# A change to a kernel

A Trainium2 kernel in raw Bass. Each change is traced through the code before it is run; then its result is given, and at the end why.

## The inputs

From the reference program:

~~~python
kernel_name = 'mk_seq_preln_d1_jaxref_r4_56402a'
_drawn_inputs = setup_inputs
def setup_inputs(seed: int=0):
    np.random.seed(seed)
    _w = jnp.asarray
    def _L0_attn_setup():
        import jax, jax.numpy as jnp
        import numpy as np
        EMBED_DIM = 512
        NUM_HEADS = 32
        HEAD_DIM = EMBED_DIM // NUM_HEADS
        BATCH = 2
        SEQ_LEN = 512
        key = jax.random.key(seed)
        ks = jax.random.split(key, 5)
        scale = 1.0 / np.sqrt(EMBED_DIM)
        x = jax.random.normal(ks[0], (BATCH, SEQ_LEN, EMBED_DIM), dtype=jnp.float32)
        Wq = jax.random.normal(ks[1], (EMBED_DIM, EMBED_DIM), dtype=jnp.float32) * scale
        Wk = jax.random.normal(ks[2], (EMBED_DIM, EMBED_DIM), dtype=jnp.float32) * scale
        Wv = jax.random.normal(ks[3], (EMBED_DIM, EMBED_DIM), dtype=jnp.float32) * scale
        Wo = jax.random.normal(ks[4], (EMBED_DIM, EMBED_DIM), dtype=jnp.float32) * scale
        return {'x': x, 'Wq': Wq, 'Wk': Wk, 'Wv': Wv, 'Wo': Wo}
    _L0_attn_in = _L0_attn_setup()
    def _L0_ffn_setup():
        import jax, jax.numpy as jnp
        import numpy as np
        HIDDEN = 512
        INTER = 1376
        LUT_SIZE = 16
        def _ghost_linear(x, idx, lut):
            w = lut[idx]
            return jnp.einsum('bsh,oh->bso', x, w)
        key = jax.random.key(seed)
        k_x, k_lut, k_g, k_u, k_d = jax.random.split(key, 5)
        x = jax.random.normal(k_x, (2, 1024, HIDDEN), dtype=jnp.float32)
        lut = jax.random.normal(k_lut, (LUT_SIZE,), dtype=jnp.float32) * 0.02
        gate_idx = jax.random.randint(k_g, (INTER, HIDDEN), 0, LUT_SIZE, dtype=jnp.int32)
        up_idx = jax.random.randint(k_u, (INTER, HIDDEN), 0, LUT_SIZE, dtype=jnp.int32)
        down_idx = jax.random.randint(k_d, (HIDDEN, INTER), 0, LUT_SIZE, dtype=jnp.int32)
        return {'x': x, 'lut': lut, 'gate_idx': gate_idx, 'up_idx': up_idx, 'down_idx': down_idx}
    _L0_ffn_in = _L0_ffn_setup()
    _d = {'L0_attn_x': _L0_attn_in['x'], 'L0_attn_Wq': _L0_attn_in['Wq'], 'L0_attn_Wk': _L0_attn_in['Wk'], 'L0_attn_Wv': _L0_attn_in['Wv'], 'L0_attn_Wo': _L0_attn_in['Wo'], 'L0_ffn_lut': _L0_ffn_in['lut'], 'L0_ffn_gate_idx': _L0_ffn_in['gate_idx'], 'L0_ffn_up_idx': _L0_ffn_in['up_idx'], 'L0_ffn_down_idx': _L0_ffn_in['down_idx']}
    _x0 = _d['L0_attn_x']
    _d['L0_attn_x'] = jax.random.normal(jax.random.fold_in(jax.random.key(seed), 1), (2, 2048, 512), dtype=_x0.dtype)
    del _x0
    return _d
def setup_inputs(seed=0):
    import zlib
    import numpy as np
    out = dict(_drawn_inputs(seed))
    spreads = {}
    factors = {}
    for name, (base, spread) in spreads.items():
        noise = np.random.default_rng([zlib.crc32(name.encode()), seed]).standard_normal(out[name].shape)
        drawn = base * np.exp(spread * noise) if base else spread * noise
        out[name] = jnp.asarray(drawn.astype(out[name].dtype))
    for name, factor in factors.items():
        out[name] = (out[name] * factor).astype(out[name].dtype)
    return out
~~~

## The kernel

This version passes the check below. Parts that the changes do not touch are left out, as marked.

~~~python
from contextlib import ExitStack
import concourse.bass as bass
from concourse import mybir
from concourse.alu_op_type import AluOpType as ALU
ACT = mybir.ActivationFunctionType
AX_X = mybir.AxisListType.X
F32 = mybir.dt.float32
F32R = mybir.dt.float32r
I16 = mybir.dt.int16
U16 = mybir.dt.uint16
I32 = mybir.dt.int32
U8 = mybir.dt.uint8
P = 128
EPS = 1e-5
KIB = 1024
def preln_attention_ghost_ffn(nc, x_in, wq_in, wk_in, wv_in, wo_in, lut_in, gate_in, up_in, down_in, out):
    B, S, D = x_in.shape
    I = gate_in.shape[0]
    LUT = lut_in.shape[0]
    K = D // P
    T = 4
    BT = T * P
    NG = B * S // BT
    GB = S // BT
    C = -(-I // P)
    HALF = LUT // 2
    HIGH_BIT = 3
    SCALE = 1.0 / float((D // 32) ** 0.5)
    def rows(c):
        return min(P, I - c * P)
    U = 3 * C
    NARROW = [slice(0, 1), slice(1, 2), slice(2, 4), slice(4, 6), slice(6, 8), slice(8, C)]
    MIRROR_ITEM = 2
    assert (D, K, C, NG, GB, LUT) == (512, 4, 11, 8, 4, 16)
    xb_dram = x_in.rearrange("b s d -> (b s) d").rearrange("(n p t) d -> n p t d", p=P, t=T)
    ob_dram = out.rearrange("b s d -> (b s) d").rearrange("(n p t) d -> n p t d", p=P, t=T)
    ctx = ExitStack()
    with ctx:
        base = 16512
        def at(name, kib, shape, dt):
            return nc.alloc_sbuf_tensor_at(name, shape, dt, offset=base + int(kib * KIB))
        def sem(name):
            return ctx.enter_context(nc.semaphore(name))
        w_at = [12 * c + (8 if c >= 4 else 0) for c in range(C)]
        w_hi = [at(f"w_hi{c}", w_at[c], [P, 3, D], F32R) for c in range(C)]
        w_lo = [at(f"w_lo{c}", w_at[c] + 6, [P, 3, D], F32R) for c in range(C)]
        x2t_hi = at("x2t_hi", 140, [P, K, BT], F32R)
        x2t_lo = at("x2t_lo", 148, [P, K, BT], F32R)
        m_hi = at("m_hi", 156, [P, K, D], F32R)
        m_lo = at("m_lo", 164, [P, K, D], F32R)
        x1 = [at("x1a", 48, [P, T, D], F32), at("x1b", 188, [P, T, D], F32)]
        h_hi = [at(f"h_hi{i}", 172 + 4 * i, [P, BT], F32R) for i in range(2)]
        h_lo = [at(f"h_lo{i}", 174 + 4 * i, [P, BT], F32R) for i in range(2)]
        h_gate = at("h_gate", 180, [P, BT], F32)
        h_full = at("h_full", 182, [P, BT], F32)
# ... lines 56 to 64 left out
        h_back = ([(at(f"h_back_hi{i}", 140 + 2 * i, [P, BT], F32R), at(f"h_back_lo{i}", 148 + 2 * i, [P, BT], F32R))
                   for i in range(4)] + [(h_hi[0], h_lo[0]), (h_hi[1], h_lo[1])]
                  + [(at("h_back_hi6", 180, [P, BT], F32R), at("h_back_lo6", 182, [P, BT], F32R))])
        xn_first = at("xn_first", 172, [P, T, D], F32)
# ... lines 69 to 87 left out
        picked = [at("picked0", 188, [P, D], F32), at("picked1", 190, [P, D], F32)]
        part = [at(f"part{i}", kib, [P, D], F32) for i, kib in enumerate((192, 194, 196, 198, 205.75))]
        high_bit = [at(f"high_bit{i}", 203 + i / 2, [P, D], U8) for i in range(2)]
        bit_mask = [at(f"bit_mask{i}", 200 + i / 2, [P, D], U8) for i in range(3)]
# ... lines 92 to 108 left out
        bank = [ctx.enter_context(nc.psum_tensor(f"bank{i}", [P, D], F32)) for i in range(8)]
        idx_dram = nc.dram_tensor("idx_scratch", (U, P, D), U8).ap()
        gate_dram = nc.dram_tensor("gate_scratch", (I, D), U16).ap()
        up_dram = nc.dram_tensor("up_scratch", (I, D), U16).ap()
        down_dram = nc.dram_tensor("down_scratch", (D, C * P), U16).ap()
        m_dram = nc.dram_tensor("m_scratch", (B, 2, P, K * D), F32).ap()
        h_dram = nc.dram_tensor("h_scratch", (C, 2, P, BT), F32).ap()
        second_dram = nc.dram_tensor("second_scratch", (P, T, D), F32).ap()
        x_planes_dram = nc.dram_tensor("x_planes_scratch", (T, 2 * P, D), U16).ap()
        x2_planes_dram = nc.dram_tensor("x2_planes_scratch", (T, 2 * P, D), U16).ap()
# ... lines 119 to 148 left out
        raw_o_loaded = [sem(f"raw_o_loaded{k}") for k in range(K)]
        raw_v_loaded = [sem(f"raw_v_loaded{k}") for k in range(K)]
        raw_hi_done = sem("raw_hi_done")
        raw_lo_done = sem("raw_lo_done")
        product_done = sem("product_done")
        product_hi = sem("product_hi")
        product_lo = sem("product_lo")
        smax_done = sem("smax_done")
        sbias_done = sem("sbias_done")
        sexp_done = sem("sexp_done")
        srec_done = sem("srec_done")
        m_stored = sem("m_stored")
        m_loaded = sem("m_loaded")
        x_loaded = [sem(f"x_loaded{i}") for i in range(2)]
        last_stored = sem("last_stored")
        x_split = sem("x_split")
        x_planes_stored = sem("x_planes_stored")
        x_planes_turned = [sem(f"x_planes_turned{i}") for i in range(2)]
        x_joined = sem("x_joined")
        x2_split = sem("x2_split")
        x2_planes_stored = [sem(f"x2_planes_stored{t}") for t in range(T)]
        x2_planes_turned = [sem(f"x2_planes_turned{t}") for t in range(T)]
        x2_joined = sem("x2_joined")
        out_stored = [sem(f"out_stored{i}") for i in range(2)]
        ln1_stats = sem("ln1_stats")
        ln1_done = sem("ln1_done")
        xt_turned = sem("xt_turned")
        xt_hi_done = sem("xt_hi_done")
        xt_lo_done = sem("xt_lo_done")
        second_loaded = sem("second_loaded")
        second_stored = sem("second_stored")
# ... lines 180 to 195 left out
        down_done = sem("down_done")
        last_down_done = sem("last_down_done")
        y_added = sem("y_added")
        GRAM, PROD, SCORE, TURN_V, MIX, FOLD = "gram", "prod", "score", "turn_v", "mix", "fold"
        groups = [(GRAM, 0), (GRAM, 1), (PROD, 0), (PROD, 1), (SCORE, 0), (SCORE, 1),
                  (TURN_V, 0), (MIX, 0), (FOLD, 0), (MIX, 1), (FOLD, 1)]
        number = {g: q for q, g in enumerate(groups)}
        LAST_ITEM = K * len(groups)
        WK, WQ, WO, WV = range(4)
        raws = [wk_in, wq_in]
        split_into = {WK: wa, WQ: wb, WO: wa}
        def raw_of(w, k):
            return raw_o[k] if w == WO else raw[(K * w + k) % 2]
        def product_bank(n):
            q = n // K
            return bank[4 * (q % 2 if q < number[(MIX, 1)] else 0) + n % K]
        def result_of(n):
            (name, b), m = groups[n // K], n % K
            if name == TURN_V:
                return [a[:, :, m * P:(m + 1) * P] for a in wb]
            pair = {GRAM: mat_x[b], SCORE: mat_x[b], PROD: mat_y[b], MIX: mat_y[b],
                    FOLD: (m_hi, m_lo) if b == 0 else mat_x[1]}[name]
            first = gram_first(m) if name == GRAM else 0
            return [a[:, m, first:] for a in pair]
        def as_result(n, tile):
            name, m = groups[n // K][0], n % K
            if name == TURN_V:
                return tile[:].rearrange("p (k d) -> p k d", k=K)
            return tile[:, gram_first(m):] if name == GRAM else tile[:]
        def gram_first(m):
            return P * min(m, K - 2)
        def is_score(n):
            return groups[n // K][0] == SCORE
        LEAVES = [1, 0, 3, 2, 5, 6, 7]
        LEAVES_AHEAD = 5
        OWN_LEAF = 4
        M_01, M_23, M_45, M_67, M_RY, M_WX = range(6)
        MERGES = 6
        def merge_count(u, which):
            return MERGES * u + which + 1
        def leaf_count(u, j):
            return len(LEAVES) * u + LEAVES.index(j) + 1
        def tile_of(u, j):
            one, five = (0, 4) if u % 2 == 0 else (4, 0)
            return picked[u % 2] if j == 0 else part[{1: one, 2: 1, 3: 2, 4: 3, 5: five, 6: one, 7: 2}[j]]
        def make_leaf(eng, u, j):
            eng.wait_ge(high_made, u + 1)
            if u and j in (1, 2, 3, 5):
                eng.wait_ge(merged, merge_count(u - 1, {1: M_45, 2: M_RY, 3: M_67, 5: M_WX}[j]))
            if u and j == 4:
                eng.wait_ge(picked_done, u)
            if j in (6, 7):
                eng.wait_ge(merged, merge_count(u, {6: M_01, 7: M_23}[j]))
            if j == 0 and u >= 2:
                eng.wait_ge(w_lo_done, u - 1)
            return tile_of(u, j)[:], high_bit[u % 2][:], lut_step[:, j:j + 1], lut[:, j:j + 1]
        timeline = []
        SETTLES = [(0, slice(0, 1)), (0, slice(1, T))] + [(g, slice(0, T)) for g in range(1, NG)]
        def settle(s):
            timeline.extend([("stats_mean", s), ("stats_var", s), ("rstd", s)])
        def normalised(n):
            timeline.extend([("norm", n), ("norm_low", n)])
        STRAIGHT = len(idx_in)
# ... lines 259 to 262 left out
        def index_steps(place):
            timeline.extend(("narrow", part_) for part_, at_ in enumerate(narrow_at) if at_ == place)
            timeline.extend(("idx_turn", u) for u, at_ in enumerate(turn_at) if at_ == place)
            timeline.extend(("idx", u) for u, at_ in enumerate(store_at) if at_ == place)
        MIRROR_AT = T * NG - 4
        AHEAD = 2
# ... lines 269 to 339 left out
        def prepare(b, kind, i):
            if kind == "T":
                timeline.extend([("turn", (b, i)), ("turn_high", (b, i)), ("turn_low", (b, i))])
            elif kind == "A":
                timeline.extend([("attend", (b, i)), ("add", (b, i))])
                if i == T - 1:
                    timeline.extend([("stats2", b), ("shift2", b), ("ln2", b)])
            elif kind == "X":
                timeline.extend([("x2", (b, i)), ("x2_high", (b, i)), ("x2_low", (b, i))])
# ... lines 349 to 370 left out
        ACT_LOOKS = (
# ... lines 372 to 378 left out
        DVE_LOOKS = (
# ... lines 380 to 387 left out
        def with_looks(counts, steps):
            for k, entry in enumerate(timeline):
                for _ in range(int(counts[k], 36) if k < len(counts) else 0):
                    next(steps)
                yield entry
            assert next(steps, None) is None
        pair_count = {item: i + 1 for i, item in enumerate(pair_order)}
        PAIRS = len(pair_order)
        second_down_count = {c: C + i + 1 for i, c in enumerate(second_down_order)}
        assert PAIRS == 2 * C and sorted(second_down_order) == list(range(C))
        ALTERNATE_FROM = pair_order.index((0, 5))
        assert all(b == 0 for b, c in pair_order[:ALTERNATE_FROM])
        def pair_bank(item):
            i = pair_count[item] - 1
            return bank[4:6] if i < ALTERNATE_FROM or (i - ALTERNATE_FROM) % 2 else bank[6:8]
        def same_before(item):
            i = pair_count[item] - 1
            if i <= ALTERNATE_FROM:
                return i if i < ALTERNATE_FROM else 0
            return i - 1 if i > ALTERNATE_FROM + 1 else ALTERNATE_FROM
        def back_slot(c):
            return c if c < 7 else c - 3
        def scale_of(g):
            return (rstd_kept[g], shift_kept[g]) if g < 2 else (rstd[g % 2], shift[g % 2])
        def times_stored(u):
            return 16 * (u // len(idx_wide) + 1)
# ... lines 414 to 428 left out
            def next(self):
                return None if self.last else Block(self.j, self.off + 1)
            def count(self, per, i):
                return per * self.n + (i + 1)
            def xt(self, t):
                return xt_second[t % 2] if self.second else xt
            def x2_bank(self, k):
                return bank[4 + k if self.first else 6 + k % 2]
        one_block = [Block(0, n) for n in range(3)]
        PREPARATION = {1: ["stats1"], 2: ["ln1", ("split", 0)], 3: [("split", 1), ("join", 0)],
                       4: [("split", 2), ("join", 1), ("attend", 0)], 5: [("split", 3), ("join", 2), ("attend", 1)],
                       6: [("join", 3), ("attend", 2)], 7: [("attend", 3), "stats2", "ln2", "split2"], 9: ["join2"]}
        def preparation(b, c):
            return [] if b.last else PREPARATION.get(c, [])
        def turned_count(b, t):
            return T * (b.n - 3) + t + 1
        def halves_of(tile):
            return tile.bitcast(U16).rearrange("p (d h) -> p h d", h=2)
        def m_count(b):
            return 32 if b.third else 32 * (b.n - 2)
        def norm_count(b, second):
            return NG + 2 if b.first else 2 * b.n + (9 if second else 8)
        def every_block(run):
            for n in range(2, NG):
                run(Block(0, n))
        blk = ctx.enter_context(nc.Block())
        @blk.sync
        def _(sp):
# ... lines 457 to 471 left out
            def load_raw(w, k):
                r = K * w + k
                if r >= 2:
                    sp.wait_ge(raw_lo_done, r - 1)
                sp.dma_start(raw[r % 2][:], raws[w][k * P:(k + 1) * P, :]).then_inc(raw_loaded[r % 2], 16)
            def load_gram(g):
                if g == 0:
                    for t in range(T):
                        sp.dma_start(xg[0][:, t, :], xb_dram[0][:, t, :]).then_inc(xg_first_loaded[t], 16)
                    return
                sp.dma_start(xg[g][:], xb_dram[g]).then_inc(xg_loaded[g], 16)
# ... lines 483 to 494 left out
                        for k in range(K):
                            sp.dma_start(raw_o[k][:], wo_in[k * P:(k + 1) * P, :]).then_inc(raw_o_loaded[k], 16)
                        sp.wait_ge(xg_normed, T * 7)
                        for k in range(K):
                            sp.dma_start(raw_v[k][:], wv_in[k * P:(k + 1) * P, :]).then_inc(raw_v_loaded[k], 16)
            sp.wait_ge(raw_lo_done, K * WV)
            sp.dma_start(x1[0][:], xb_dram[0]).then_inc(x_loaded[0], 16)
            def flat(tile):
                return tile[:].rearrange("p k d -> p (k d)").bitcast(F32)
            def load_x(b):
                sp.dma_start(x1[b.home][:], xb_dram[b.n]).then_inc(x_loaded[b.home], 16)
            def store(b):
                if b.last:
                    for t in range(T):
                        sp.wait_ge(y_added, b.count(T, t))
                        sp.dma_start(ob_dram[b.n][:, t, :], x1[b.home][:, t, :]).then_inc(last_stored, 16)
                    return
                sp.wait_ge(y_added, b.count(T, T - 1))
                sp.dma_start(ob_dram[b.n], x1[b.home][:]).then_inc(out_stored[b.home], 16)
            def reload_x(b):
                sp.wait_ge(out_stored[b.home], 16 * (b.j + (b.off - 2) // 2 if b.off % 2 == 0 else b.loads))
                load_x(b)
            def load_m(b):
                if not b.third:
                    sp.wait_ge(attn_done, T * b.n)
                    sp.wait_ge(x2_joined, T * (b.n - 3))
                for i, half in enumerate((m_hi, m_lo)):
                    sp.dma_start(flat(half), m_dram[0 if b.third else 1, i]).then_inc(m_loaded, 16)
            def turn_planes(b):
                def by_half(dram):
                    return dram.rearrange("(h p) d -> p h d", h=2)
# ... lines 526 to 538 left out
            def load_h(c):
                slot = back_slot(c)
                for i, half in enumerate(h_back[slot]):
                    sp.dma_start(half[:].bitcast(F32), h_dram[c, i]).then_inc(h_loaded[slot], 16)
# ... lines 543 to 573 left out
            sp.wait_ge(second_stored, 16)
            sp.dma_start(x1[0][:], second_dram).then_inc(second_back, 16)
            for c in range(7, C - 1):
                sp.wait_ge(down_done, second_down_count[c - 3])
                load_h(c)
            store(second)
            reload_x(Block(0, 3))
            for n in range(2, NG):
                b = Block(0, n)
                if not b.last:
                    turn_planes(b.next())
                store(b)
                if n + 2 < NG:
                    reload_x(Block(0, n + 2))
                    load_m(Block(0, n + 2))
            sp.wait_ge(out_stored[0], 16 * (NG // 2))
            sp.wait_ge(out_stored[1], 16 * (NG // 2 - 1))
            sp.wait_ge(last_stored, 16 * T)
        @blk.gpsimd
        def _(pool):
            pool.dma_start(lut[:], lut_in.rearrange("(a n) -> a n", a=1).to_broadcast([P, LUT])).then_inc(lut_loaded, 16)
            pool.memset(ident[:], 0.0).then_inc(const_made, 1)
            pool.wait_ge(const_made, 1)
            pool.affine_select(out=ident[:], in_=ident[:], compare_op=ALU.not_equal, fill=1.0, base=0,
                               pattern=[[-1, P]], channel_multiplier=1).then_inc(const_made, 1)
            pool.memset(power[:], -0.5).then_inc(power_made, 1)
            pool.wait_ge(power_made, 1)
            def narrow(part_):
                run, done = NARROW[part_], idx_narrowed[part_]
                span = slice(run.start * P, min(run.stop * P, I))
                for src, dst in ((gate_in, gate_dram), (up_in, up_dram)):
                    pool.dma_start(dst[span, :], src[span, :]).then_inc(done, 16)
                pool.dma_start(down_dram[:, span], down_in[:, span]).then_inc(done, 16)
                if run.stop == C:
                    pool.dma_start(down_dram[:, I:C * P], down_in[:, 0:C * P - I]).then_inc(done, 16)
            def store_idx(u):
                slot = u % len(idx_wide)
                pool.wait_ge(idx_turned[slot], times_stored(u))
                dst = idx_in[u][:] if u < STRAIGHT else idx_dram[u]
                pool.dma_start(dst, idx_wide[slot][:]).then_inc(idx_stored[slot], 16)
            def low(out_, whole, high):
                return pool.tensor_tensor(out_, whole, high.bitcast(F32), ALU.subtract)
            def root(n, scale, tiles=slice(0, T)):
                pool.wait_ge(var_made, n)
                pool.tensor_tensor(scale[:, tiles], var[:, tiles], power[:, tiles], ALU.pow).then_inc(rstd_made, 1)
            for stage, arg in timeline:
                if stage == "narrow":
                    narrow(arg)
                if stage == "idx":
                    store_idx(arg)
                if stage == "rstd":
                    g, tiles = SETTLES[arg]
                    root(arg + 1, scale_of(g)[0], tiles)
                if stage in ("stats1", "stats2"):
                    second = stage == "stats2"
                    root(norm_count(one_block[arg], second), rstd[second])
            def ffn(b):
                for c in range(C):
                    n = rows(c)
                    if c < C - 1:
                        pool.wait_ge(h_hi_done, b.count(C, c))
                        low(h_lo[c % 2][0:n, :], h_whole[c % 2][0:n, :], h_hi[c % 2][0:n, :]).then_inc(h_lo_done, 1)
                    for step in preparation(b, c):
                        if step in ("stats1", "stats2"):
                            second = step == "stats2"
                            root(norm_count(b.next(), second), rstd[second])
            every_block(ffn)
        @blk.scalar
        def _(act):
            def fetch_idx(u):
                act.wait_ge(idx_stored[u % len(idx_wide)], times_stored(u))
                act.dma_start(idx_in[u % 3][:], idx_dram[u]).then_inc(idx_back[u % 3], 16)
            def load_gram(g):
                if g >= 4:
                    act.wait_ge(xg_normed, T * (g - 3))
                act.dma_start(xg[g % 4][:], xb_dram[g]).then_inc(xg_loaded[g % 4], 16)
            def make_leaves(u, some):
                if u == 0:
                    act.wait_ge(step_made, 1)
                for j in some:
                    tile, high, step, entry = make_leaf(act, u, j)
                    act.activation(tile, high, ACT.Identity, bias=entry, scale=step).then_inc(leaf_made, 1)
                    yield
            def weight_high(u):
# ... lines 658 to 666 left out
                if u == 30:
                    act.wait_ge(second_stored, 16)
                act.copy(w_hi[c][:, kind, :], picked[u % 2][:]).then_inc(w_hi_done, 1)
            def look_up():
                yield from make_leaves(0, LEAVES[:LEAVES_AHEAD])
                for u in range(U):
                    yield from make_leaves(u, LEAVES[LEAVES_AHEAD:])
                    if u + 1 < U:
                        yield from make_leaves(u + 1, LEAVES[:LEAVES_AHEAD])
                    act.wait_ge(picked_done, u + 1)
                    if u + 3 < U:
                        fetch_idx(u + 3)
                        yield
                    weight_high(u)
                    yield
            def turn_first(step):
                b = one_block[0]
                if step == "x2":
                    act.wait_ge(product_done, K * (number[(MIX, 1)] + 1))
                    for k in range(K):
                        x2_high(b, k)
                elif step[0] == "ln1":
                    if step[1] == 0:
                        for u in range(U - len(idx_wide), U):
                            act.wait_ge(idx_stored[u % len(idx_wide)], times_stored(u))
                    normalise(b, 0, [step[1]])
# ... lines 693 to 707 left out
            def x_high(b, t):
                act.wait_ge(xt_turned, b.count(T, t))
                if b.first and t == 0:
                    act.wait_ge(raw_lo_done, K * WV)
                elif b.second:
                    if t >= 2:
                        act.wait_ge(attn_done, b.count(T, t - 2))
                elif b.third and t == 0:
                    act.wait_ge(down_done, second_down_count[C - 1])
                else:
                    act.wait_ge(attn_done, b.count(T, t - 1))
                act.copy(b.xt(t)[0][:].rearrange("p k s -> p (k s)"), bank[6][:]).then_inc(xt_hi_done, 1)
            def x2_high(b, k):
                act.wait_ge(x2_turned, b.count(K, k))
                if b.third and k == 0:
                    act.wait_ge(down_done, second_down_count[3])
                act.copy(b.x2t[0][:, k, :], b.x2_bank(k)[:]).then_inc(x2_hi_done, 1)
            for stage, arg in with_looks(ACT_LOOKS, look_up()):
# ... lines 726 to 773 left out
                if stage == "mirror":
                    (hi, lo), turned = mat_x[arg], bank[4 * arg:4 * arg + 3]
                    act.wait_ge(mirrored, arg + 1)
                    act.copy(hi[:, 2:K, 0:2 * P], turned[0][:].rearrange("p (k d) -> p k d", k=2))
# ... lines 778 to 797 left out
                if stage == "h_high":
# ... lines 799 to 807 left out
                    elif c == 0:
                        act.wait_ge(x2_turned, K)
                    into = h_kept[0] if b else h_hi[c % 2]
                    act.copy(into[0:n, :], h_full[0:n, :]).then_inc(h_hi_done, 1)
            def joined_high(b, t):
                act.wait_ge(x_joined, turned_count(b, t))
                act.wait_ge(attn_done, b.count(T, t - 1))
                act.copy(xt[0][:].rearrange("p k s -> p (k s)"), xn[:, t, :]).then_inc(xt_hi_done, 1)
            def joined2_high(b, k):
                act.copy(x2t_hi[:, k, :].rearrange("p (t s) -> p t s", t=T), xn[:, :, k * P:(k + 1) * P]).then_inc(x2_hi_done, 1)
            def ffn(b):
                for c in range(C):
                    n = rows(c)
                    act.wait_ge(gate_done, b.count(C, c))
                    act.wait_ge(down_done, b.count(C, c - 2 if c >= 2 else -1))
                    act.activation(h_silu[c % 2][0:n, :], bank[4][0:n, :], ACT.Silu).then_inc(silu_done, 1)
                    act.wait_ge(h_done, b.count(C, c))
                    act.copy(h_hi[c % 2][0:n, :], h_whole[c % 2][0:n, :]).then_inc(h_hi_done, 1)
                    for step in preparation(b, c):
                        if step == "ln1":
                            act.wait_ge(x2_lo_done, b.count(K, K - 1))
                            normalise(b.next(), 0)
                        elif step == "ln2":
                            act.wait_ge(xt_lo_done, b.next().count(T, T - 1))
                            normalise(b.next(), 1)
                        elif step[0] == "join":
                            joined_high(b.next(), step[1])
                if not b.last:
                    act.wait_ge(x2_joined, turned_count(b.next(), T - 1))
                    act.wait_ge(up_done, b.count(C, C - 1))
                    for k in range(K):
                        joined2_high(b.next(), k)
            every_block(ffn)
        @blk.tensor
        def _(pe):
            def products(out_, terms):
                last = None
                for i, ((lh, ll), (rh, rl)) in enumerate(terms):
                    for j, (a, b) in enumerate(((lh, rh), (ll, rh), (lh, rl))):
                        last = pe.matmul(out_, a, b, start=(i == 0 and j == 0), stop=(i == len(terms) - 1 and j == 2))
                return last
            def turn_x(b, t):
                pe.wait_ge(ln1_done, b.count(T, t))
                if b.first and t == 0:
                    pe.wait_ge(product_lo, K * (number[(MIX, 0)] + 1))
                elif b.third and t == 0:
                    pe.wait_ge(silu_done, PAIRS)
                elif t == 0:
                    pe.wait_ge(x2_lo_done, b.count(K, -1))
                else:
                    pe.wait_ge(xt_lo_done, b.count(T, t - 1))
                for k in range(K):
                    last = pe.transpose(bank[6][:, k * P:(k + 1) * P], b.xn[:, t, k * P:(k + 1) * P], ident[:])
                last.then_inc(xt_turned, 1)
            def attend(b, t):
# ... lines 863 to 871 left out
                hi, lo = b.xt(t)
                products(bank[7][:], [((hi[:, k, :], lo[:, k, :]), (m_hi[:, k, :], m_lo[:, k, :]))
                                      for k in range(K)]).then_inc(attn_done, 1)
            def turn_x2_by_tile(b):
                for t in range(T):
                    pe.wait_ge(ln2_done, b.count(T, t))
                    for k in range(K):
                        last = pe.transpose(b.x2_bank(k)[:, t * P:(t + 1) * P], b.xn[:, t, k * P:(k + 1) * P], ident[:])
                        if t == T - 1:
                            last.then_inc(x2_turned, 1)
            def turn_x2(b, k):
                if k == 0:
                    pe.wait_ge(ln2_done, b.count(T, T - 1))
                if k >= 2:
                    pe.wait_ge(x2_lo_done, b.count(K, k - 2))
                for t in range(T):
                    last = pe.transpose(b.x2_bank(k)[:, t * P:(t + 1) * P], b.xn[:, t, k * P:(k + 1) * P], ident[:])
                last.then_inc(x2_turned, 1)
            def gate_or_up(tile, c, kind, b, fresh=False):
                n = rows(c)
                for k in range(K):
                    if fresh:
                        pe.wait_ge(x2_lo_done, b.count(K, k))
                    wh, wl = (w[c][:, kind, k * P:k * P + n] for w in (w_hi, w_lo))
                    xh, xl = (x[:, k, :] for x in b.x2t)
                    for j, (a, x) in enumerate(((wh, xh), (wl, xh), (wh, xl))):
                        last = pe.matmul(tile[0:n, :], a, x, start=(k == 0 and j == 0), stop=(k == K - 1 and j == 2))
                return last
            def down_tile(t, c, h, start, stop):
                n, tokens = rows(c), slice(t * P, (t + 1) * P)
                hi, lo = (half[0:n, tokens] for half in h)
                w = w_hi[c][0:n, 2, :], w_lo[c][0:n, 2, :]
                for j, (a, x) in enumerate(((hi, w[0]), (lo, w[0]), (hi, w[1]))):
                    last = pe.matmul(bank[t][:], a, x, start=start and j == 0, stop=stop and j == 2)
                return last
            operands = {PROD: (mat_x, wa), SCORE: (wb, mat_y), MIX: (mat_x, wa), FOLD: (wb, mat_y)}
            before = {PROD: GRAM, SCORE: PROD, MIX: SCORE, FOLD: MIX}
            weight = {PROD: WK, SCORE: WQ, MIX: WO}
            pe.wait_ge(const_made, 2)
            for stage, arg in timeline:
                if stage == "gram":
                    i, batch = arg, arg // (T * GB)
                    pe.wait_ge(xg_lo_done, i + 1)
                    start, stop = i % (T * GB) == 0, i % (T * GB) == T * GB - 1
                    hi, lo = xg_hi[i % 4], xg_lo[i % 4]
                    for m in range(K):
                        rows_of, cols = slice(m * P, (m + 1) * P), slice(gram_first(m), D)
                        for j, (a, b) in enumerate(((hi, hi), (lo, hi), (hi, lo))):
                            last = pe.matmul(bank[4 * batch + m][:, cols], a[:, rows_of], b[:, cols],
                                             start=start and j == 0, stop=stop and j == 2)
                        if stop:
                            last.then_inc(product_done, 1)
                    if not stop:
                        last.then_inc(xg_used, 1)
                    elif i + 4 < T * NG:
                        pe.wait_ge(product_done, K * (batch + 1))
                        pe.sem_inc(xg_used, 1)
                if stage == "mirror":
# ... lines 930 to 932 left out
                    for i, half in enumerate(mat_x[b]):
                        source = half[:].bitcast(F32)
                        for j, (row, col) in enumerate(pairs):
                            pe.transpose(bank[4 * b + i][:, j * P:(j + 1) * P], source[:, row, col * P:(col + 1) * P], ident[:])
                        last = pe.transpose(bank[4 * b + 2][:, i * P:(i + 1) * P], source[:, 0, P:2 * P], ident[:])
                    last.then_inc(mirrored, 1)
                if stage == "product":
# ... lines 940 to 944 left out
                    if name == TURN_V:
# ... lines 946 to 948 left out
                        last.then_inc(product_done, 1)
                        continue
                    left, right = operands[name]
                    left = left[b] if name in (PROD, MIX) else left
# ... lines 953 to 978 left out
                if stage == "down":
                    b, c = arg
                    h = h_hi[c % 2], h_lo[c % 2]
                    if b == 0:
                        pe.wait_ge(h_lo_done, pair_count[arg])
# ... lines 984 to 991 left out
                        pe.wait_ge(h_loaded[slot], 32 * (2 if c >= 7 else 1))
                        h = h_back[slot]
                    start = c == (C - 1 if b else 0)
                    stop = c == (second_down_order[-1] if b else C - 1)
                    for t in range(T):
                        if b and start:
                            pe.wait_ge(y_added, t + 1)
                        last = down_tile(t, c, h, start, stop)
                    last.then_inc(down_done, 1)
            def ffn(b):
                def down(c):
                    pe.wait_ge(h_lo_done, b.count(C, c))
                    if c == 0:
                        pe.wait_ge(y_added, b.count(T, -1))
                    for t in range(T):
                        last = down_tile(t, c, (h_hi[c % 2], h_lo[c % 2]), c == 0, c == C - 1)
                        if b.last and c == C - 1:
                            last.then_inc(last_down_done, 1)
                    if not (b.last and c == C - 1):
                        last.then_inc(down_done, 1)
                for c in range(C):
                    for kind, done, read in ((0, gate_done, silu_done), (1, up_done, h_done)):
                        pe.wait_ge(read, b.count(C, c - 1))
                        gate_or_up(bank[4 + kind], c, kind, b, c == 0 and kind == 0).then_inc(done, 1)
                    for step in preparation(b, c):
                        if step[0] == "attend":
                            attend(b.next(), step[1])
                    if c:
                        down(c - 1)
                down(C - 1)
            every_block(ffn)
        @blk.vector
        def _(dve):
            def stats_of(x, t):
                dve.bn_stats(bn[:, t, :], x[:, t, :]).then_inc(bn_made, 1)
            def stats_mean(n, tiles=slice(0, T)):
                dve.wait_ge(bn_made, T * (n - 1) if tiles.stop == T else tiles.stop)
                dve.memset(unused[:], 0.0)
                for t in range(tiles.start, tiles.stop):
                    last = dve.bn_aggr(mv[:, t, :], bn[:, t, :])
                last.then_inc(mv_made, 1)
            def stats_var(n, tiles=slice(0, T)):
                dve.wait_ge(mv_made, n)
                dve.tensor_scalar(var[:, tiles], mv[:, tiles, 1], EPS, None, ALU.add).then_inc(var_made, 1)
            def stats_shift(n, scale, bias, done, tiles=slice(0, T)):
                dve.wait_ge(rstd_made, n)
                dve.scalar_tensor_tensor(out=bias[:, tiles], in0=mv[:, tiles, 0], scalar=-1.0, in1=scale[:, tiles], op0=ALU.mult,
                                         op1=ALU.mult).then_inc(done, 1)
            def merge(bit, keep, other):
                return dve.copy_predicated(keep[:], bit_mask[bit][:], other[:])
            def pairs_of(byte):
                return byte * 257
            def find_bit(u, bit):
                dve.tensor_scalar(bit_mask[bit][:].bitcast(I16), idx_in[u % 3][:].bitcast(I16), pairs_of(1 << bit),
                                  None, ALU.bitwise_and).then_inc(bits_found, 1)
            def find_high(u):
                if u < STRAIGHT:
                    dve.wait_ge(idx_stored[u], 16)
                else:
                    dve.wait_ge(idx_back[u % 3], 16 * (u // 3))
                dve.tensor_scalar(high_bit[u % 2][:].bitcast(I16), idx_in[u % 3][:].bitcast(I16), HIGH_BIT, pairs_of(1),
                                  ALU.logical_shift_right, ALU.bitwise_and).then_inc(high_made, 1)
            def low(out_, whole, high):
                return dve.tensor_tensor(out_, whole, high.bitcast(F32), ALU.subtract)
            def weight_low(u):
                c, kind = u // 3, u % 3
                dve.wait_ge(w_hi_done, u + 1)
                low(w_lo[c][:, kind, :], picked[u % 2][:], w_hi[c][:, kind, :]).then_inc(w_lo_done, 1)
            def look_up():
                find_high(0)
# ... lines 1062 to 1064 left out
                for u in range(U):
# ... lines 1066 to 1073 left out
                    tile, high, step, entry = make_leaf(dve, u, OWN_LEAF)
                    dve.tensor_scalar(tile, high, step, entry, ALU.mult, ALU.add).then_inc(own_leaf_made, 1)
                    yield
                    if u + 1 < U:
# ... lines 1078 to 1110 left out
            def x_low(b, t):
                dve.wait_ge(xt_hi_done, b.count(T, t))
                hi, lo = (a[:].rearrange("p k s -> p (k s)") for a in b.xt(t))
                dve.tensor_tensor(lo, bank[6][:], hi.bitcast(F32), ALU.subtract).then_inc(xt_lo_done, 1)
            def add_attention(b, t):
                dve.wait_ge(attn_done, b.count(T, t))
                dve.wait_ge(ln1_done, b.count(T, t))
                dve.tensor_tensor(b.x1[:, t, :], bank[7][:], b.x1[:, t, :], ALU.add).then_inc(x1_done, 1)
                if t:
                    dve.wait_ge(x1_done, b.count(T, t - 1))
                    stats_of(b.x1, t - 1)
            def x2_low(b, k):
                dve.wait_ge(x2_hi_done, b.count(K, k))
                hi, lo = b.x2t
                dve.tensor_tensor(lo[:, k, :], b.x2_bank(k)[:], hi[:, k, :].bitcast(F32), ALU.subtract).then_inc(x2_lo_done, 1)
            def add_y(b):
                if not b.last:
                    dve.wait_ge(down_done, b.count(C, C - 1))
                if b.second:
                    dve.wait_ge(second_back, 16)
                for t in range(T):
                    if b.last:
                        dve.wait_ge(last_down_done, t + 1)
                    dve.tensor_tensor(x1[b.home][:, t, :], bank[t][:], x1[b.home][:, t, :], ALU.add).then_inc(y_added, 1)
            def stats1(b):
                n = norm_count(b, False)
                dve.wait_ge(x_loaded[b.home], 16 * b.loads)
                dve.wait_ge(ln1_done, b.count(T, -1))
                for t in range(T):
                    stats_of(b.x1, t)
                stats_mean(n)
                stats_var(n)
                stats_shift(n, rstd[0], shift[0], ln1_stats)
            def stats2(b, n):
                dve.wait_ge(x1_done, b.count(T, T - 1))
                if b.first:
                    dve.wait_ge(xg_normed, T * NG)
                else:
                    dve.wait_ge(ln2_done, b.count(T, -1))
                stats_of(b.x1, T - 1)
                stats_mean(n)
                stats_var(n)
            first = one_block[0]
            for stage, arg in with_looks(DVE_LOOKS, look_up()):
# ... lines 1155 to 1189 left out
                if stage == "mirror":
                    lo, turned = mat_x[arg][1], bank[4 * arg:4 * arg + 3]
                    dve.wait_ge(mirrored, arg + 1)
                    dve.tensor_copy(lo[:, 2:K, 0:2 * P], turned[1][:].rearrange("p (k d) -> p k d", k=2)).then_inc(mirror_taken, 1)
# ... lines 1194 to 1240 left out
            def split(b, t):
                dve.wait_ge(ln1_done, b.count(T, t))
                if t:
                    dve.wait_ge(x_planes_stored, 16 * turned_count(b, t - 1))
                dve.tensor_copy(x_planes[:], halves_of(xn[:, t, :])).then_inc(x_split, 1)
            def split2(b, t):
                dve.wait_ge(ln2_done, b.count(T, t))
                dve.tensor_copy(x2_planes[t][:], halves_of(xn[:, t, :])).then_inc(x2_split, 1)
            def joined(tile, turned):
                return dve.tensor_copy(tile.bitcast(U16).rearrange("p (k s h) -> p k h s", k=K, h=2),
                                       turned[:].rearrange("p k (h s) -> p k h s", h=2))
            def join(b, t):
                dve.wait_ge(x_planes_turned[t % 2], 16 * (2 * (b.n - 3) + t // 2 + 1))
                joined(xn[:, t, :], x_turned[t % 2]).then_inc(x_joined, 1)
                dve.wait_ge(xt_hi_done, b.count(T, t))
                hi, lo = (a[:].rearrange("p k s -> p (k s)") for a in xt)
                low(lo, xn[:, t, :], hi).then_inc(xt_lo_done, 1)
            def join2(b, t):
                dve.wait_ge(x2_planes_turned[t], 16 * (b.n - 2))
                joined(xn[:, t, :], x2_turned_planes[t]).then_inc(x2_joined, 1)
            def joined2_low(b, k):
                dve.wait_ge(x2_hi_done, b.count(K, k))
                hi, lo = (a[:, k, :].rearrange("p (t s) -> p t s", t=T) for a in (x2t_hi, x2t_lo))
                low(lo, xn[:, :, k * P:(k + 1) * P], hi).then_inc(x2_lo_done, 1)
            def ffn(b):
                for c in range(C):
# ... lines 1267 to 1269 left out
                    if c == C - 1:
                        dve.wait_ge(h_lo_done, b.count(C, c - 1))
                    dve.tensor_tensor(h_whole[c % 2][0:n, :], bank[5][0:n, :], h_silu[c % 2][0:n, :], ALU.mult).then_inc(h_done, 1)
                    if c == C - 1:
                        dve.wait_ge(h_hi_done, b.count(C, c))
                        low(h_lo[c % 2][0:n, :], h_whole[c % 2][0:n, :], h_hi[c % 2][0:n, :]).then_inc(h_lo_done, 1)
                    for s in preparation(b, c):
                        if s == "stats1":
# ... lines 1278 to 1299 left out
_INS = ["L0_attn_x", "L0_attn_Wq", "L0_attn_Wk", "L0_attn_Wv", "L0_attn_Wo", "L0_ffn_lut", "L0_ffn_gate_idx",
        "L0_ffn_up_idx", "L0_ffn_down_idx"]
_ARGS = ["x_in", "wq_in", "wk_in", "wv_in", "wo_in", "lut_in", "gate_in", "up_in", "down_in"]
def kernel(**inputs):
# ... lines 1304 to 1309 left out
    for name, arg in zip(_INS, _ARGS):
        a = _np.ascontiguousarray(inputs[name])
        arrays[f"in_{name}"] = a
        args[arg] = nc.dram_tensor(f"in_{name}", a.shape, _mybir.dt.from_np(a.dtype), kind="ExternalInput").ap()
    shape = arrays["in_L0_attn_x"].shape
    out = nc.dram_tensor("out_dram", shape, _mybir.dt.float32, kind="ExternalOutput").ap()
# ... lines 1316 to 1319 left out
~~~

## The check

Each version is built for the chip and then run in the instruction-level simulator with its race detector on. The run must end, and the outputs must be finite and agree with the reference within bounds. A version can fail by a data race, a semaphore race, a deadlock, NaN or inf, wrong values, a read of memory that it has not written, or a refusal by the build. The simulator fills memory that was never written with NaN and refuses most reads of bytes that still belong to an earlier tile.

## Change 1, to the kernel above

~~~diff
--- before.py
+++ after.py
@@ -24,6 +24,7 @@
     GB = S // BT
     C = -(-I // P)
     HALF = LUT // 2
+    LEFT, RIGHT = slice(0, D // 2), slice(D // 2, D)
     HIGH_BIT = 3
     SCALE = 1.0 / float((D // 32) ** 0.5)
     def rows(c):
@@ -161,6 +162,8 @@
         m_loaded = sem("m_loaded")
         x_loaded = [sem(f"x_loaded{i}") for i in range(2)]
         last_stored = sem("last_stored")
+        right_added = sem("right_added")
+        right_stored = sem("right_stored")
         x_split = sem("x_split")
         x_planes_stored = sem("x_planes_stored")
         x_planes_turned = [sem(f"x_planes_turned{i}") for i in range(2)]
@@ -507,7 +510,8 @@
                 if b.last:
                     for t in range(T):
                         sp.wait_ge(y_added, b.count(T, t))
-                        sp.dma_start(ob_dram[b.n][:, t, :], x1[b.home][:, t, :]).then_inc(last_stored, 16)
+                        part = LEFT if t == T - 1 else slice(0, D)
+                        sp.dma_start(ob_dram[b.n][:, t, part], x1[b.home][:, t, part]).then_inc(last_stored, 16)
                     return
                 sp.wait_ge(y_added, b.count(T, T - 1))
                 sp.dma_start(ob_dram[b.n], x1[b.home][:]).then_inc(out_stored[b.home], 16)
@@ -589,6 +593,7 @@
             sp.wait_ge(out_stored[0], 16 * (NG // 2))
             sp.wait_ge(out_stored[1], 16 * (NG // 2 - 1))
             sp.wait_ge(last_stored, 16 * T)
+            sp.wait_ge(right_stored, 16)
         @blk.gpsimd
         def _(pool):
             pool.dma_start(lut[:], lut_in.rearrange("(a n) -> a n", a=1).to_broadcast([P, LUT])).then_inc(lut_loaded, 16)
@@ -838,6 +843,8 @@
                     for k in range(K):
                         joined2_high(b.next(), k)
             every_block(ffn)
+            act.wait_ge(right_added, 1)
+            act.dma_start(ob_dram[NG - 1][:, T - 1, RIGHT], Block(0, NG - 1).x1[:, T - 1, RIGHT]).then_inc(right_stored, 16)
         @blk.tensor
         def _(pe):
             def products(out_, terms):
@@ -1131,6 +1138,12 @@
                 for t in range(T):
                     if b.last:
                         dve.wait_ge(last_down_done, t + 1)
+                    if b.last and t == T - 1:
+                        dve.tensor_tensor(x1[b.home][:, t, LEFT], bank[t][:, LEFT], x1[b.home][:, t, LEFT],
+                                          ALU.add).then_inc(y_added, 1)
+                        dve.tensor_tensor(x1[b.home][:, t, RIGHT], bank[t][:, RIGHT], x1[b.home][:, t, RIGHT],
+                                          ALU.add).then_inc(right_added, 1)
+                        continue
                     dve.tensor_tensor(x1[b.home][:, t, :], bank[t][:], x1[b.home][:, t, :], ALU.add).then_inc(y_added, 1)
             def stats1(b):
                 n = norm_count(b, False)
~~~

### Trace

1. The diff, hunk by hunk.
- Hunk 1 defines `LEFT, RIGHT = slice(0, 256), slice(256, 512)`, column ranges of D = 512.
- Hunk 2 adds the semaphores `right_added` and `right_stored`.
- Hunk 3, SP `store(b)` for the last block: tile t = 3 stores only `LEFT` of `x1[b.home]` into `ob_dram[7]`; tiles 0 to 2 store `slice(0, D)`. Uses `y_added` and `last_stored`, and a local name `part`.
- Hunk 4 adds `sp.wait_ge(right_stored, 16)` at the end of SP.
- Hunk 5, ACT after `every_block(ffn)`: waits on `right_added` >= 1, then issues a DMA from `Block(0, NG - 1).x1[:, 3, RIGHT]` to `ob_dram[7][:, 3, RIGHT]`, incrementing `right_stored` by 16.
- Hunk 6, DVE `add_y`: for the last block and t = 3, the add from `bank[3]` becomes two adds, LEFT incrementing `y_added` and RIGHT incrementing `right_added`.

2. The name `part`. An outer list `part = [at(f"part{i}", ...)]` exists and `tile_of` reads it. Does the new assignment overwrite it? The assignment sits inside the function `store`, so it binds a local. `store` assigns it before its two uses and never needs the outer list. `tile_of` still sees the tiles.

3. Count of `y_added`. `count(per, i)` is `per * self.n + (i + 1)`. NG = 2 * 2048 / 512 = 8, so the last block has n = 7. SP waits `b.count(T, t)` = 29, 30, 31, 32 for t = 0 to 3. Blocks 0 to 6 take the unchanged line four times each, giving 28. In block 7, t = 0, 1, 2 fall through to the unchanged line: 29, 30, 31. At t = 3 the LEFT add gives 32, the RIGHT add does not touch `y_added`, and `continue` skips the full add. The total stays 32, all from DVE. The value 32 now means that LEFT of tile 3 is written, which is exactly the range SP reads after `sp.wait_ge(y_added, b.count(T, t))`.

4. Other waiters on `y_added`. PE has `pe.wait_ge(y_added, b.count(T, -1))` = 4n at c == 0, at most 28, and `pe.wait_ge(y_added, t + 1)` in the timeline, at most 4. The non-last `store` waits 4n + 4, at most 28 for n = 6. No printed waiter other than the t = 3 store needs 32, so nobody relies on 32 covering RIGHT.

5. PSUM reads of `bank[3]`. Can PE still write the bank while the two adds read it? In `down(C - 1)` of the last block each `down_tile(t, ...)` ends with `last.then_inc(last_down_done, 1)`, attached to the final matmul into `bank[t]`. DVE waits `dve.wait_ge(last_down_done, t + 1)` = 4 before the new branch, so both adds come after it. `down(C - 1)` is the last call in PE's `ffn`, and `every_block(ffn)` is PE's last line, so no matmul follows. ACT in block 7 reads `bank[4]` for Silu only, since `preparation` returns `[]` for `b.last`. Both readers of `bank[3]` are DVE, so no two engines meet in the bank.

6. The two adds against each other. The first reads and writes columns 0 to 255 of tile 3, bytes 6144 to 7167 of each partition row of `x1`; the second uses columns 256 to 511, bytes 7168 to 8191. The Trainium skill, "VectorE: DVE Perf Modes", warns that a same-engine read after write is not safe without a semaphore. Here the second add reads nothing that the first wrote. That page's hang needs two SBUF inputs starting in different quadrants; each add has one SBUF input and one PSUM input, all starting at partition 0. One PSUM input, fp32, offset 1024 bytes in the bank: legal and aligned.

7. Earlier writer of `x1[:, 3, RIGHT]`. `add_attention(b, 3)` wrote the whole row on DVE, and `stats2` waits `dve.wait_ge(x1_done, b.count(T, T - 1))` during the preceding block's preparation, long before `add_y` of block 7. The split adds read the bytes the single add read, behind that same wait.

8. SP's LEFT store against the RIGHT add. After `y_added` reaches 32 the DMA reads `x1[home][:, 3, 0:256]` while DVE may be writing `x1[home][:, 3, 256:512]`. Are the bytes disjoint? Per partition the DMA reads 6144 to 7167 and DVE writes 7168 to 8191. They touch but do not overlap.

9. ACT's DMA source. `right_added` has one increment, of 1, from DVE on completion of the RIGHT add, and one wait for 1. The DMA reads exactly the bytes that add wrote. Is `Block(0, 7).x1` the tile `x1[b.home]`? `__init__` is left out, so the definition of `.x1` is not printed. The printed lines tie the two: `load_x` fills `x1[b.home]` and increments `x_loaded[b.home]`; `stats1` waits on `x_loaded[b.home]` and reads `b.x1`; `add_attention` adds into `b.x1` and `add_y` adds onto `x1[b.home]`. The residual chain for block 7 is right only if both name one tile, and it is right in the passing version. The index form `b.x1[:, t, :]` is also the one used on it there.

10. DRAM coverage. `ob_dram[7]` has shape [128, 4, 512]. Tiles 0 to 2 are written whole by SP, tile 3 columns 0 to 255 by SP, columns 256 to 511 by ACT. Every element is named once, and the two tile-3 destinations are disjoint. Each half is 128 rows of 1024 contiguous bytes, fp32 to fp32, no cast, so issue from ACT is allowed; `fetch_idx` and `load_gram` show `act.dma_start` in use.

11. Completion counts. SP still issues four DMAs on `last_stored`, 4 * 16 = 64, matching `sp.wait_ge(last_stored, 16 * T)`. `right_stored` starts at 0, gets 16 from one DMA, and SP waits for the full 16. The Trainium skill, "DMA: Bandwidth & Descriptors", states that only the full count means the data has landed; a dedicated semaphore waited to 16 meets that. The kernel does not end before the RIGHT half is in DRAM.

12. Deadlock. Does the RIGHT add depend on anything ACT does after its new wait? ACT's last prior instruction is the `h_hi` copy at c = 10, incrementing `h_hi_done`. That leads to DVE's `h_lo_done`, PE's `down(10)`, `last_down_done` 1 to 4, then the adds. All ACT contributions are issued before `act.wait_ge(right_added, 1)`, and only the DMA follows it. The call of `add_y` in DVE's `ffn` is in lines left out; the passing wait for `y_added` = 32 shows that it runs for block 7 through t = 3, so `right_added` fires once. The chain has no cycle.

13. Resources. Two more semaphores; no SBUF or PSUM is added. The full semaphore list is partly left out, so the total cannot be formed; the printed ones number a few dozen against 256 on the core.

14. Weighing. No fault was found in counts, coverage, banks or wait order. The riskiest new access is ACT's DMA read of `x1[:, 3, RIGHT]`, closed by `act.wait_ge(right_added, 1)` against the increment on the RIGHT add. Next is SP's LEFT read beside the RIGHT write, closed by `part = LEFT if t == T - 1`. The arithmetic is elementwise and unchanged. The remaining doubt is the semaphore total. The version should pass.

Verdict before the run: it passes the check (chance of passing: 92 in 100).

### Result

The version passed the check.

## Why change 1 passed

A near version failed with a data race:

~~~text
PsumBankConflict: PSUM bank conflict (core 0): DVE READ(bank3) and the earlier PE WRITE(bank3) both use PSUM bank 3, partitions 0-31, and nothing orders them: the earlier instruction is PE instruction #4455 and engine DVE is only synchronized with PE instructions through #4452.
Prior Instruction I-7851 :  PE Matmult out=[dt.float32@bank3_set+256:[[512, 128], [1, 256]]] in=[dt.float32r@w_lo10_70_set+1280:[[1536, 96], [1, 256]], dt.float32r@h_hi0_77_set+384:[[512, 96], [1, 128]]] start_tensor_calc=False stop_tensor_calc=True tile_size=(128, 128) tile_position=(0, 0)  update:S[last_down_done]++1
[cut]
~~~

From that version to this one:

~~~diff
--- before.py
+++ after.py
@@ -905,10 +905,10 @@
                         last = pe.matmul(tile[0:n, :], a, x, start=(k == 0 and j == 0), stop=(k == K - 1 and j == 2))
                 return last
-            def down_tile(t, c, h, start, stop, part=slice(0, D)):
+            def down_tile(t, c, h, start, stop):
                 n, tokens = rows(c), slice(t * P, (t + 1) * P)
                 hi, lo = (half[0:n, tokens] for half in h)
-                w = w_hi[c][0:n, 2, part], w_lo[c][0:n, 2, part]
+                w = w_hi[c][0:n, 2, :], w_lo[c][0:n, 2, :]
                 for j, (a, x) in enumerate(((hi, w[0]), (lo, w[0]), (hi, w[1]))):
-                    last = pe.matmul(bank[t][:, part], a, x, start=start and j == 0, stop=stop and j == 2)
+                    last = pe.matmul(bank[t][:], a, x, start=start and j == 0, stop=stop and j == 2)
                 return last
             operands = {PROD: (mat_x, wa), SCORE: (wb, mat_y), MIX: (mat_x, wa), FOLD: (wb, mat_y)}
@@ -1012,10 +1012,5 @@
                         pe.wait_ge(y_added, b.count(T, -1))
                     for t in range(T):
-                        h = h_hi[c % 2], h_lo[c % 2]
-                        if b.last and c == C - 1 and t == T - 1:
-                            for part in (LEFT, RIGHT):
-                                down_tile(t, c, h, False, part == RIGHT, part).then_inc(last_down_done, 1)
-                            continue
-                        last = down_tile(t, c, h, c == 0, c == C - 1)
+                        last = down_tile(t, c, (h_hi[c % 2], h_lo[c % 2]), c == 0, c == C - 1)
                         if b.last and c == C - 1:
                             last.then_inc(last_down_done, 1)
@@ -1147,5 +1142,4 @@
                         dve.tensor_tensor(x1[b.home][:, t, LEFT], bank[t][:, LEFT], x1[b.home][:, t, LEFT],
                                           ALU.add).then_inc(y_added, 1)
-                        dve.wait_ge(last_down_done, T + 1)
                         dve.tensor_tensor(x1[b.home][:, t, RIGHT], bank[t][:, RIGHT], x1[b.home][:, t, RIGHT],
                                           ALU.add).then_inc(right_added, 1)
~~~

The split was most exposed at `bank[3]`, which both new adds read. It holds because PE still writes the bank whole, `pe.matmul(bank[t][:], ...)`, and `last.then_inc(last_down_done, 1)` sits on the final matmul of each tile. The value 4, awaited by `dve.wait_ge(last_down_done, t + 1)` before both adds, therefore comes only after every write to bank 3.

The near version also split PE's work with `for part in (LEFT, RIGHT)`, one increment per half. The same wait for 4 was then met after LEFT's three matmuls, and `dve.wait_ge(last_down_done, T + 1)` guarded only the RIGHT add. The message fits this: the PE write is `bank3_set+256`, 256 wide, so RIGHT, and it is #4455 while DVE is synchronized through #4452, three matmuls earlier. The DVE read is not quoted. The RIGHT add stands behind the wait for `T + 1`, which #4455 itself satisfies, so a read synchronized only through #4452 is the LEFT add.

The bank rule is in the message and in the Trainium skill, "PSUM — Partial Sum Buffer", which agree. Two engines in one bank and quadrant collide, by that page even on disjoint columns; the page adds that matmuls complete in program order, so the increment on the last one covers the earlier ones.

In SBUF the halves are disjoint byte ranges, and `act.wait_ge(right_added, 1)` orders the RIGHT store. A run on the chip: not run.

The trace in hindsight. Step 5 decided it: `last_down_done` = 4 follows the last matmul into `bank[3]`, and no matmul comes after.

Step 14 ranked ACT's DMA read as riskiest; the only failure shown lies at the bank of step 5.

Several steps rested on left-out lines. Step 3 took `b.last` as n = 7 and assumed four adds per earlier block. Step 7 assumed the `stats2` call, step 9 inferred that `.x1` is `x1[b.home]`, and step 12 inferred the `add_y` call.

The pass settles the semaphore total for the build, and the agreeing output settles the `.x1` inference and the DRAM coverage in the simulator.

To carry over. When a final PSUM evacuation is split by columns to start stores earlier, check that the semaphore value awaited before the first half fires after the last matmul into that whole bank. Disjoint columns of one bank and quadrant do not separate a PE write from a DVE read.
